# A change to a kernel

A Trainium2 kernel in Tile for eight cores. Each change is traced through the code before it is run; then its result is given, and at the end why.

## The inputs

From the reference program:

~~~python
kernel_name = 'mk_prb_d2_jaxref_r4_b72f57'
~~~

The reference program's inputs, by name, type and shape, before any split over the cores:

~~~text
L0_attn_x: bfloat16 [4, 512, 512]
L0_attn_Wq: bfloat16 [512, 512]
L0_attn_bq: bfloat16 [512]
L0_attn_Wk: bfloat16 [512, 128]
L0_attn_bk: bfloat16 [128]
L0_attn_Wv: bfloat16 [512, 128]
L0_attn_bv: bfloat16 [128]
L0_attn_Wo: bfloat16 [128, 512]
L0_attn_bo: bfloat16 [512]
L0_ffn_w_gate: bfloat16 [512, 8]
L0_ffn_w1: bfloat16 [8, 512, 1024]
L0_ffn_w3: bfloat16 [8, 512, 1024]
L0_ffn_w2: bfloat16 [8, 1024, 512]
L1_attn_w_qkv: bfloat16 [512, 1536]
L1_attn_w_out: bfloat16 [512, 512]
L1_ffn_w_fc: bfloat16 [1280, 512]
L1_ffn_w_proj: bfloat16 [512, 1280]
~~~

## The kernel

This version passes the check below. Parts that the changes do not touch are left out, as marked.

~~~python
# ... lines 1 to 3 stand in the diff
import concourse.bass as bass
from concourse.replica_groups import get_cc_xor_peer_info, get_hbm_peer
OP = mybir.AluOpType
AF = mybir.ActivationFunctionType
AX = mybir.AxisListType
BF = mybir.dt.bfloat16
F32 = mybir.dt.float32
U32 = mybir.dt.uint32
CAP = 96
FT = 266
NEG = -1.0e30
GROUPS = [list(range(8))]
SC = 1.0 / float(np.sqrt(np.float32(32.0)))
def input_shard_spec():
    ab = ("core_a", "core_b")
    e8 = ("core_a", "core_b", "hbm")
    return {
        "L0_attn_x": (ab, None, None),
        "L0_ffn_w1": (e8, None, None),
        "L0_ffn_w3": (e8, None, None),
        "L0_ffn_w2": (e8, None, None),
    }
def _tables():
    bf = ml_dtypes.bfloat16
    i = np.arange(128)
    ident = np.eye(128)
# ... lines 30 to 32 left out
    iota = np.broadcast_to(np.arange(CAP)[None, :], (128, CAP))
    cb = np.concatenate([ident, stri, iota, tri_t], axis=1).astype(bf)
# ... lines 35 to 38 left out
    ft = np.zeros((2, 128, FT), np.float32)
    mt = np.zeros((2, 128, 768), np.float32)
    for h in range(2):
        for t, ti in enumerate((h, 3 - h, 1 - h, 2 + h)):
            ft[h, :, t * 64:(t + 1) * 64] = cs[ti]
        ft[h, :, 256] = h
        ft[h, :, 257] = 1 - h
        ft[h, :, 258:266] = np.arange(8)
        mt[h, :, 128:256] = tri_add
        mt[h, :, 640:768] = tri_add
        if h == 0:
            mt[h, :, 0:128] = NEG
        else:
            mt[h, :, 256:384] = NEG
    return cb, ft, mt.astype(bf)
def kernel(tc, ins, outs):
    nc = tc.nc
    out = outs[0]
    PE, V, S, G, SP = nc.tensor, nc.vector, nc.scalar, nc.gpsimd, nc.sync
    pid = SP.partition_id()
    hb = pid % 2
    cb_np, ft_np, mt_np = _tables()
    cb_d = nc.inline_tensor(cb_np, name="cb_d")
    ft_d = nc.inline_tensor(ft_np, name="ft_d")
    mt_d = nc.inline_tensor(mt_np, name="mt_d")
    def after(dma, first):
        tc.add_manual_dep(dma.ins, first.ins.name,
                          mybir.DependencyInfo(mybir.DependencyClass.Sync, mybir.DependencyReason.DATA),
                          reason="load behind the exchange")
    def order(later, first):
        tc.add_manual_dep(later.ins, first.ins.name,
# ... lines 70 to 129 stand in the diff
        G.memset(spad[:], 0.0)
        onesf = per.tile([128, 128], F32, name="onesf")
        G.memset(onesf[:], 1.0)
        st = per.tile([128, 4, 6], F32, name="st")
        mv = per.tile([128, 4, 2], F32, name="mv")
# ... lines 135 to 153 stand in the diff
                PE.transpose(p[:, c * 128:(c + 1) * 128], x[:, t, c * 128:(c + 1) * 128], ident)
            eng(xT[:, t, 0:4].rearrange("p c n -> p (c n)"), p[:, 0:512])
        pg = mm_ps()
        for c in range(4):
            PE.matmul(pg[:, 0:8], ones[:], wgt[:, c, :], start=c == 0, stop=c == 3)
# ... lines 159 to 166 stand in the diff
            for c in range(4):
                PE.matmul(pg2[:, 8 * t:8 * t + 8], xT[:, t, c, :], wgt[:, c, :], start=c == 0, stop=c == 3)
        lg = per.tile([128, 2, 8], F32, name="lg")
        for t in range(2):
            V.scalar_tensor_tensor(lg[:, t, :], csg[:], nmu[:, t:t + 1], pg2[:, 8 * t:8 * t + 8], OP.mult, OP.add)
            V.tensor_scalar(lg[:, t, :], lg[:, t, :], rstd[:, t:t + 1], None, OP.mult)
        th = per.tile([128, 2, 8], F32, name="th")
        S.activation(th[:], lg[:], AF.Tanh, scale=1.0 / 30.0)
        mx = per.tile([128, 2, 8], F32, name="mx")
        ix = per.tile([128, 2, 8], U32, name="ix")
        ixf = per.tile([128, 2, 2], F32, name="ixf")
        mk = per.tile([128, 2, 8], BF, name="mk")
        m0 = per.tile([128, 2, 8], F32, name="m0")
        for t in range(2):
            V.max_with_indices(mx[:, t, :], ix[:, t, :], th[:, t, :])
        V.tensor_copy(ixf[:], ix[:, :, 0:2])
        for t in range(2):
            V.tensor_scalar(m0[:, t, :], io8, ixf[:, t, 0:1], None, OP.is_equal)
            V.scalar_tensor_tensor(mk[:, t, :], io8, ixf[:, t, 1:2], m0[:, t, :], OP.is_equal, OP.add)
        pp = mm_ps()
        PE.matmul(pp[:, 0:8], stri, mk[:, 0, :], start=True, stop=True)
        PE.matmul(pp[:, 8:16], ones[:], mk[:, 0, :], start=True, stop=False)
# ... lines 189 to 195 stand in the diff
            PE.transpose(p[:, t * 128:(t + 1) * 128], spad[:, t, :], ident)
        V.tensor_copy(xT[:, :, 4, :], p[:, 0:512].rearrange("p (t n) -> p t n", t=4))
        pcs = mm_ps()
        for c in range(4):
            PE.matmul(pcs[:, 0:256], ones[:], wall[:, c, 128:384], start=c == 0, stop=c == 3)
        S.copy(rpad[0:1, 128:384], pcs[0:1, 0:256])
        qk = per.tile([128, 4, 256], F32, name="qk")
        vv = per.tile([128, 4, 128], BF, name="vv")
        def project(t, lo, hi):
            p = mm_ps()
            for c in range(4):
                PE.matmul(p[:, lo:hi], xT[:, t, c, :], wall[:, c, lo:hi], start=c == 0, stop=False)
            PE.matmul(p[:, lo:hi], xT[:, t, 4, :], rpad[:, lo:hi], start=False, stop=True)
            return p
        for t in (2, 3, 0, 1):
            p = project(t, 128, 384)
            S.activation(qk[:, t, 128:256], p[:, 128:256], AF.Copy, scale=rstd[:, t:t + 1])
            S.activation(vv[:, t, :], p[:, 256:384], AF.Copy, scale=rstd[:, t:t + 1])
        posm = per.tile([128, 16], F32, name="posm")
        V.scalar_tensor_tensor(posm[:], pp[:, 0:16], 1.0, mk[:].rearrange("p t e -> p (t e)"), OP.add, OP.mult)
        posb = per.tile([128, 2, 8], BF, name="posb")
        V.tensor_scalar(posb[:].rearrange("p t e -> p (t e)"), posm[:], -1.0, None, OP.add)
        oh = per.tile([128, 2, 8, CAP], BF, name="oh")
        xn = per.tile([128, 2, 512], BF, name="xn")
        for t in range(2):
            V.tensor_scalar(xn[:, t, :], x[:, t, :], mv[:, t, 0:1], rstd[:, t:t + 1], OP.subtract, OP.mult)
        for (t, hf, eng) in ((0, 0, V), (1, 0, V), (0, 1, V), (1, 1, V)):
            es = slice(4 * hf, 4 * hf + 4)
            ohl = eng.tensor_tensor(oh[:, t, es], iota.unsqueeze(1).broadcast_to([128, 4, CAP]),
                              posb[:, t, es].unsqueeze(2).broadcast_to([128, 4, CAP]), OP.is_equal)
        snd = per.tile([128, 8, 4, CAP], BF, name="snd")
        for hf in range(2):
            for c in range(4):
                p = mm_ps()
                for t in range(2):
                    PE.matmul(p[:, 0:4 * CAP], xn[:, t, c * 128:(c + 1) * 128], oh[:, t, 4 * hf:4 * hf + 4, :],
                              start=t == 0, stop=t == 1)
                dst = snd[:, 4 * hf:4 * hf + 4, c, :]
                src = p[:, 0:4 * CAP].rearrange("p (e s) -> p e s", e=4)
                if c % 2 == 0:
                    V.tensor_copy(dst, src)
                else:
                    S.copy(dst, src)
        rx = per.tile([128, 8, 4, CAP], BF, name="rx")
        with tc.collective(replica_groups=GROUPS, shared_outs=[rx[:]], sems=1) as cc:
            (sem,) = cc.sems
            inc = cc.remote_dma_broadcast_einops(rx[:], snd[:], remote_sem=sem, rearrange="R p S c f -> S p R c f")
            cc.wait_inc(sem, inc, acquire=[rx[:]])
        fq = per.tile([128, 4, 4, 2, 32], F32, name="fq", tag="bs")
        with nc.allow_low_precision(reason="folded query weight is a bf16 matmul operand"):
            w5 = wq[:].rearrange("p c (h g d) -> p (c h) g d", h=4, g=4)
            fq4 = fq[:].rearrange("p c h g d -> p (c h) g d")
            G.tensor_tensor(fq4, w5[:, :, 0:2, :], w5[:, :, 2:4, :], OP.add)
            for c in range(4):
                G.tensor_tensor(wall[:, c, 0:128].rearrange("p (h d) -> p h d", h=4), fq[:, c, :, 0, :], fq[:, c, :, 1, :], OP.add)
# ... lines 251 to 263 stand in the diff
        sm = per.tile([128, 2], F32, name="sm")
        for t in range(2):
            S.activation(ex[:, t, :], th[:, t, :], AF.Exp, scale=30.0, bias=nm[:, t:t + 1], accum_out=sm[:, t:t + 1])
        V.reciprocal(sm[:], sm[:])
        V.tensor_scalar(sm[:], sm[:], 0.5, None, OP.mult)
        wg = per.tile([128, 2, 8], F32, name="wg")
# ... lines 270 to 279 stand in the diff
            ta = wk.tile([128, nh, 2, 16], F32, name=f"ta{h0}")
# ... lines 281 to 287 stand in the diff
        nmx = per.tile([128, 8], F32, name="nmx")
        sme = per.tile([128, 2, 4], F32, name="sme")
        pA = per.tile([128, 4, 256], BF, name="pA")
        pB = per.tile([128, 4, 512], BF, name="pB")
        pT = per.tile([128, 4, 6, 128], BF, name="pT")
        ysb = per.tile([128, 2, 128], BF, name="ysb")
# ... lines 294 to 299 stand in the diff
                PE.transpose(p[:, t * 128:(t + 1) * 128], qr[:, t, 0:4, :].rearrange("p h d -> p (h d)"), ident)
            for t in range(4):
                s = 2 + slot[t]
                PE.transpose(p[:, s * 128:(s + 1) * 128], qr[:, t, 4:8, :].rearrange("p h d -> p (h d)"), ident)
            V.tensor_copy(qT[:].rearrange("p t n -> p (t n)"), p[:, 0:256])
            V.tensor_copy(kT[:].rearrange("p t n -> p (t n)"), p[:, 256:768])
            yield
            for t in range(2):
                mask, keys, pr_ = (mka, kTf[:, 128:384], pA) if t == 0 else (mkb, kTf, pB)
                n = 256 if t == 0 else 512
                for hh in range(2):
                    for h in (2 * hh, 2 * hh + 1):
                        o = 4 * t + h
                        p = mm_ps()
                        PE.matmul(p[:, 0:n], ident, mask, start=True, stop=False)
                        PE.matmul(p[:, 0:n], qT[32 * h:32 * h + 32, t, :], keys[32 * h:32 * h + 32, :], start=False, stop=True)
                        V.tensor_reduce(nmx[:, o:o + 1], p[:, 0:n], AX.X, OP.max)
                        V.tensor_scalar(nmx[:, o:o + 1], nmx[:, o:o + 1], -SC, None, OP.mult)
                        S.activation(pr_[:, h, :], p[:, 0:n], AF.Exp, scale=SC, bias=nmx[:, o:o + 1], accum_out=sme[:, t, h:h + 1])
                    yield
            V.reciprocal(sme[:], sme[:])
            for h in range(4):
                p = tr_ps()
                for b in range(2):
                    PE.transpose(p[:, b * 128:(b + 1) * 128], pA[:, h, b * 128:(b + 1) * 128], ident)
                for b in range(4):
                    PE.transpose(p[:, (2 + b) * 128:(3 + b) * 128], pB[:, h, b * 128:(b + 1) * 128], ident)
                if h % 2 == 0:
                    V.tensor_copy(pT[:, h].rearrange("p t n -> p (t n)"), p[:, 0:768])
                else:
                    S.copy(pT[:, h].rearrange("p t n -> p (t n)"), p[:, 0:768])
                if h % 2 == 1:
                    yield
            kt_tile = [3, 2, 0, 1]
            py = mm_ps()
            for t in range(2):
                blocks = [(0, 2), (1, 0)] if t == 0 else [(2 + b, kt_tile[b]) for b in range(4)]
                for h in range(4):
                    for n, (b, kt) in enumerate(blocks):
                        PE.matmul(py[:, t * 128 + h * 32:t * 128 + h * 32 + 32], pT[:, h, b, :], vv[:, kt, h * 32:h * 32 + 32],
                                  start=n == 0, stop=n == len(blocks) - 1)
            V.tensor_tensor(ysb[:].rearrange("p t (h d) -> p (t h) d", h=4), py[:, 0:256].rearrange("p (g d) -> p g d", d=32),
                            sme[:].rearrange("p t h -> p (t h)").unsqueeze(2).broadcast_to([128, 8, 32]), OP.mult)
            yield
            p = tr_ps()
            for t in range(2):
                PE.transpose(p[:, t * 128:(t + 1) * 128], ysb[:, t, :], ident)
            V.tensor_copy(yT[:].rearrange("p t n -> p (t n)"), p[:, 0:256])
            yield
            for t in range(2):
                p = mm_ps()
                PE.matmul(p[:], yT[:, t, :], wo[:], start=True, stop=False)
                PE.matmul(p[:], ones[:], bo[:], start=False, stop=True)
                V.tensor_tensor(xa[:, t, :], p[:], x[:, t, :], OP.add)
            yield
# ... lines 355 to 380 stand in the diff
        wpj = per.tile([128, 4, 1280], BF, name="wpj")
        wqkv = per.tile([128, 4, 1536], BF, name="wqkv")
        wout = per.tile([128, 4, 512], BF, name="wout")
        for (dst, src_) in ((w2, ins["L0_ffn_w2"][0]), (wfc, ins["L1_ffn_w_fc"]), (wpj, ins["L1_ffn_w_proj"]),
                            (wqkv, ins["L1_attn_w_qkv"]), (wout, ins["L1_attn_w_out"])):
            after(SP.dma_start(out=dst[:], in_=src_[:, :].rearrange("(c p) n -> p c n", p=128)), gate)
        ow = per.tile([128, 2, 8, CAP], BF, name="ow")
        owT = per.tile([CAP, 8, 2, 128], BF, name="owT")
        for t in range(2):
            G.tensor_tensor(ow[:, t], oh[:, t], wg[:, t, :].unsqueeze(2).broadcast_to([128, 8, CAP]), OP.mult)
            p = tr_ps()
            for e in range(8):
                PE.transpose(p[0:CAP, e * 128:(e + 1) * 128], ow[:, t, e, :], ident)
            S.copy(owT[:, :, t, :], p[0:CAP, :].rearrange("p (e n) -> p e n", e=8))
        asum = per.tile([128, 2, 4], F32, name="asum")
        for (w, j) in ((wfc, 0), (wpj, 1)):
            wf = w[:].rearrange("p c n -> p (c n)")
            for q in range(4):
                junk = wk.tile([128, 1280], BF, name="junk")
                with nc.allow_low_precision(reason="discarded elementwise output"):
                    S.activation(junk[:], wf[:, q * 1280:(q + 1) * 1280], AF.Abs, accum_out=asum[:, j, q:q + 1])
        am = per.tile([128, 2], F32, name="am")
        thr = per.tile([128, 2], F32, name="thr")
        nthr = per.tile([128, 2], F32, name="nthr")
        fsc = per.tile([128, 1], F32, name="fsc")
        pm = mm_ps()
        PE.matmul(pm[:, 0:8], onesf[:], asum[:].rearrange("p j q -> p (j q)"), start=True, stop=True)
        V.tensor_reduce(am[:], pm[:, 0:8].rearrange("p (j q) -> p j q", j=2), AX.X, OP.add)
        V.tensor_scalar(am[:], am[:], 1.0 / 655360.0, 1e-5, OP.mult, OP.max)
        V.tensor_scalar(thr[:], am[:], 0.7, None, OP.mult)
        V.tensor_scalar(nthr[:], am[:], -0.7, None, OP.mult)
        V.tensor_tensor(fsc[:], am[:, 0:1], am[:, 0:1], OP.mult)
        V.tensor_tensor(fsc[:], fsc[:], am[:, 1:2], OP.mult)
        for (w, j) in ((wfc, 0), (wpj, 1)):
            wf = w[:].rearrange("p c n -> p (c n)")
            for q in range(8):
                ws = wf[:, q * 640:(q + 1) * 640]
# ... lines 418 to 530 stand in the diff
                    rows = slice(64 * jj + 32 * j2, 64 * jj + 32 * j2 + 32)
                    PE.matmul(pa[:, j2, 0:256], kvo[rows, 0, m, 0:128], q1[rows, m, :], start=True, stop=True)
                    PE.matmul(pa[:, j2, 256:384], kvo[rows, 0, m, 128:256], q1[rows, m, 128:256], start=True, stop=True)
                S.activation(peo[:, m, 2 * jj:2 * jj + 2, :], pa[:, :, 0:384], AF.Exp, scale=SC)
# ... lines 535 to 543 stand in the diff
                    rows = slice(64 * jj + 32 * j2, 64 * jj + 32 * j2 + 32)
                    PE.matmul(pa[:, j2, 0:128], kvp[rows, 0, m, 0:128], q1[rows, m, 128:256], start=True, stop=True)
# ... lines 546 to 551 stand in the diff
                    rows = slice(32 * j, 32 * j + 32)
                    hc = slice(m * 128 + 32 * j, m * 128 + 32 * j + 32)
                    def lw(v, o):
                        return v[:, hc] if isv == 0 else o
                    pz = po[rows, isv]
                    PE.matmul(pz[:, 0:256], lw(vo[:, 0], ones[:, 0:32]), peo[:, m, j, 0:256], start=True, stop=False)
                    PE.matmul(pz[:, 128:256], lw(vo[:, 1], ones[:, 0:32]), peo[:, m, j, 256:384], start=False, stop=False)
                    PE.matmul(pz[:, 128:256], lw(vp[:, 0], ones[:, 0:32]), pep[:, m, j, 0:128], start=False, stop=False)
                    PE.matmul(pz[:, 0:128], lw(vs[:, 0], of[:, 0, :]), pep[:, m, j, 128:256], start=False, stop=False)
                    PE.matmul(pz[:, 128:256], lw(vs[:, 1], of[:, 1, :]), pep[:, m, j, 128:256], start=False, stop=True)
# ... lines 562 to 604 stand in the diff
~~~

## The check

Each version is built for the chip and then run in the instruction-level simulator with its race detector on. The run must end, and the outputs must be finite and agree with the reference within bounds. A version can fail by a data race, a semaphore race, a deadlock, NaN or inf, wrong values, a read of memory that it has not written, or a refusal by the build. The simulator fills memory that was never written with NaN and refuses most reads of bytes that still belong to an earlier tile. Tile gives a tile its slot at its first write; tiles of one tag take their slots in the order in which the code first writes them, while other ready work may be reordered; a deadlock over slots is found when the kernel is built. The race detector takes semaphore waits and drains, with what follows from them, as order. Queue order serves between TensorE's matmuls and transposes, except in the row-tile case below; on another engine it does not order a compute instruction's write after an earlier compute instruction's read, whatever the distance. It also counts as data races, when nothing orders them, two engines on one PSUM bank and 32-partition quadrant, reads included; two matmuls from different row tiles of one tiling mode into one bank and quadrant; and two Pool instructions in which different Q7 cores both read or both write the same 16 partitions, the cores being counted from each operand's start partition. A wait on an engine's compute instruction covers its earlier compute instructions. Most reads of SBUF or PSUM bytes last written under another tensor's name are refused, padding included.

## Change 1, to the kernel above

~~~diff
--- before.py
+++ after.py
@@ -1,3 +1,4 @@
+import contextlib
 import numpy as np
 import ml_dtypes
 from concourse import mybir
@@ -70,60 +71,55 @@
                           mybir.DependencyInfo(mybir.DependencyClass.NoSync, mybir.DependencyReason.DATA),
                           reason="issue order")
         return later
+    PEO = {mybir.EngineType.PE}
     with tc.sbuf_pool(name="per", bufs=1) as per, \
             tc.sbuf_pool(name="wk", bufs=2) as wk, \
-            tc.psum_pool(name="ps", bufs=3) as psp, \
             tc.psum_pool(name="pt", bufs=2) as ptp:
-        half = [None, 1]
-        def pair_ps():
-            return psp.tile([128, 2, 512], F32, name="a")
+        singles = contextlib.ExitStack()
+        psp = singles.enter_context(tc.psum_pool(name="ps", bufs=6))
         def mm_ps():
-            if half[1] == 1:
-                half[0], half[1] = pair_ps(), 0
-            else:
-                half[1] = 1
-            return half[0][:, half[1], :]
+            return psp.tile([128, 512], F32, name="a")
         def tr_ps():
             return ptp.tile([128, 1024], BF, name="t")
         x = per.tile([128, 4, 512], BF, name="x")
         x_in = ins["L0_attn_x"]
         offs = [hb * 128, 384 - hb * 128, 128 - hb * 128, 256 + hb * 128]
-        for t in range(2):
-            SP.dma_start(out=x[:, t, :], in_=x_in[0, bass.ds(offs[t], 128), :])
         cb = per.tile([128, 384 + CAP], BF, name="cb")
         S.dma_start(out=cb[:], in_=cb_d[:, :])
         ident, stri, iota, tri_t = cb[:, 0:128], cb[:, 128:256], cb[:, 256:256 + CAP], cb[:, 256 + CAP:384 + CAP]
         wgt = per.tile([128, 4, 8], BF, name="wgt")
         S.dma_start(out=wgt[:], in_=ins["L0_ffn_w_gate"][:, :].rearrange("(c p) n -> p c n", p=128))
-        ft = per.tile([128, FT], F32, name="ft")
-        SP.dma_start(out=ft[:], in_=ft_d[bass.ds(hb, 1), :, :].rearrange("o p n -> p (o n)"))
-        for t in range(2, 4):
+        for t in range(4):
             SP.dma_start(out=x[:, t, :], in_=x_in[0, bass.ds(offs[t], 128), :])
-        flg = ft[:, 256:258]
-        io8 = ft[:, 258:266]
         wall = per.tile([128, 4, 384], BF, name="wall")
         wq = per.tile([128, 4, 512], BF, name="wq")
-        S.dma_start(out=wall[:, :, 128:256], in_=ins["L0_attn_Wk"][:, :].rearrange("(c p) n -> p c n", p=128))
-        S.dma_start(out=wall[:, :, 256:384], in_=ins["L0_attn_Wv"][:, :].rearrange("(c p) n -> p c n", p=128))
-        SP.dma_start(out=wq[:], in_=ins["L0_attn_Wq"][:, :].rearrange("(c p) n -> p c n", p=128))
         rpad = per.tile([128, 384], BF, name="rpad")
         V.memset(rpad[:], 0.0)
         bq = per.tile([128, 512], BF, name="bq")
         bo = per.tile([128, 512], BF, name="bo")
         V.memset(bo[:], 0.0)
+        dmy = per.tile([128, 4], F32, name="dmy")
+        V.memset(dmy[:], 1.0)
+        S.dma_start(out=rpad[32:33, 128:256], in_=ins["L0_attn_bk"][:].rearrange("(o n) -> o n", o=1))
+        S.dma_start(out=rpad[32:33, 256:384], in_=ins["L0_attn_bv"][:].rearrange("(o n) -> o n", o=1))
+        S.activation(dmy[:], dmy[:], AF.Sqrt)
+        SP.dma_start(out=wall[:, :, 128:256], in_=ins["L0_attn_Wk"][:, :].rearrange("(c p) n -> p c n", p=128))
+        SP.dma_start(out=wall[:, :, 256:384], in_=ins["L0_attn_Wv"][:, :].rearrange("(c p) n -> p c n", p=128))
+        ft = per.tile([128, FT], F32, name="ft")
+        SP.dma_start(out=ft[:], in_=ft_d[bass.ds(hb, 1), :, :].rearrange("o p n -> p (o n)"))
+        flg = ft[:, 256:258]
+        io8 = ft[:, 258:266]
+        w13 = per.tile([128, 2, 4, 1024], BF, name="w13")
+        w1, w3 = w13[:, 0], w13[:, 1]
+        SP.dma_start(out=w1, in_=ins["L0_ffn_w1"][0].rearrange("(c p) n -> p c n", p=128))
+        SP.dma_start(out=w3, in_=ins["L0_ffn_w3"][0].rearrange("(c p) n -> p c n", p=128))
+        SP.dma_start(out=wq[:], in_=ins["L0_attn_Wq"][:, :].rearrange("(c p) n -> p c n", p=128))
         SP.dma_start(out=bq[32:33, :], in_=ins["L0_attn_bq"][:].rearrange("(o n) -> o n", o=1))
-        SP.dma_start(out=rpad[32:33, 128:256], in_=ins["L0_attn_bk"][:].rearrange("(o n) -> o n", o=1))
-        SP.dma_start(out=rpad[32:33, 256:384], in_=ins["L0_attn_bv"][:].rearrange("(o n) -> o n", o=1))
         SP.dma_start(out=bo[0:1, :], in_=ins["L0_attn_bo"][:].rearrange("(o n) -> o n", o=1))
         mt = per.tile([128, 768], BF, name="mt")
         SP.dma_start(out=mt[:], in_=mt_d[bass.ds(hb, 1), :, :].rearrange("o p n -> p (o n)"))
         mka, mkb = mt[:, 0:256], mt[:, 256:768]
-        w13 = per.tile([128, 2, 4, 1024], BF, name="w13")
-        w1, w3 = w13[:, 0], w13[:, 1]
-        SP.dma_start(out=w1, in_=ins["L0_ffn_w1"][0].rearrange("(c p) n -> p c n", p=128))
-        SP.dma_start(out=w3, in_=ins["L0_ffn_w3"][0].rearrange("(c p) n -> p c n", p=128))
         wo = per.tile([128, 512], BF, name="wo")
-        SP.dma_start(out=wo[:], in_=ins["L0_attn_Wo"][:, :])
         ones = per.tile([128, 128], BF, name="ones")
         V.memset(ones[:], 1.0)
         spad = per.tile([128, 4, 128], BF, name="spad")
@@ -135,19 +131,16 @@
         rstd = per.tile([128, 4], F32, name="rstd")
         nmu = per.tile([128, 4], F32, name="nmu")
         sd = per.tile([128, 4], F32, name="sd")
-        dmy = per.tile([128, 4], F32, name="dmy")
         xT = per.tile([128, 4, 5, 128], BF, name="xT")
         csg = per.tile([128, 8], F32, name="csg")
-        def stats(a, b, behind=None):
-            for t in range(a, b):
-                i1 = V.bn_stats(st[:, t, :], x[:, t, :])
-                if behind is not None:
-                    order(i1, behind)
+        def stats():
+            for t in range(4):
+                V.bn_stats(st[:, t, :], x[:, t, :])
                 V.bn_aggr(mv[:, t, :], st[:, t, :])
-            V.tensor_scalar(sd[:, a:b], mv[:, a:b, 1], 1e-5, None, OP.add)
-            S.activation(sd[:, a:b], sd[:, a:b], AF.Sqrt)
-            V.tensor_scalar(nmu[:, a:b], mv[:, a:b, 0], -1.0, None, OP.mult)
-            return V.reciprocal(rstd[:, a:b], sd[:, a:b])
+            V.tensor_scalar(sd[:], mv[:, :, 1], 1e-5, None, OP.add)
+            S.activation(sd[:], sd[:], AF.Sqrt)
+            V.tensor_scalar(nmu[:], mv[:, :, 0], -1.0, None, OP.mult)
+            V.reciprocal(rstd[:], sd[:])
         def transpose_x(t, eng):
             p = tr_ps()
             for c in range(4):
@@ -159,8 +152,7 @@
         transpose_x(0, S.copy)
         transpose_x(1, S.copy)
         V.tensor_copy(csg[:], pg[:, 0:8])
-        rs01 = stats(0, 2)
-        stats(2, 4, rs01)
+        stats()
         S.activation(dmy[:], sd[:], AF.Tanh)
         pg2 = mm_ps()
         for t in range(2):
@@ -189,7 +181,7 @@
         PE.matmul(pp[:, 8:16], stri, mk[:, 1, :], start=False, stop=True)
         V.tensor_copy(spad[:, :, 0], nmu[:])
         V.tensor_copy(spad[:, :, 32], sd[:])
-        transpose_x(2, V.tensor_copy)
+        transpose_x(2, S.copy)
         transpose_x(3, S.copy)
         p = tr_ps()
         for t in range(4):
@@ -251,13 +243,6 @@
             rq = V.tensor_reduce(rpad[32:33, 0:128].rearrange("p (h d) -> p h d", h=4),
                                  bq[32:33, :].rearrange("p (h g d) -> p h d g", h=4, g=4), AX.X, OP.add)
         order(rq, ohl)
-        pcs = mm_ps()
-        for c in range(4):
-            PE.matmul(pcs[:, 0:128], ones[:], wall[:, c, 0:128], start=c == 0, stop=c == 3)
-        S.copy(rpad[0:1, 0:128], pcs[0:1, 0:128])
-        for t in range(2):
-            p = project(t, 0, 128)
-            S.activation(qk[:, t, 0:128], p[:, 0:128], AF.Copy, scale=rstd[:, t:t + 1])
         nm = per.tile([128, 2], F32, name="nm")
         order(V.tensor_scalar(nm[:], mx[:, :, 0], -30.0, None, OP.mult), ohl)
         ex = per.tile([128, 2, 8], F32, name="ex")
@@ -270,10 +255,9 @@
         for t in range(2):
             V.scalar_tensor_tensor(wg[:, t, :], ex[:, t, :], sm[:, t:t + 1], mk[:, t, :], OP.mult, OP.mult)
         qr = per.tile([128, 4, 8, 32], BF, name="qr")
-        for t in (2, 3, 0, 1):
-            h0, eng = (0, V) if t < 2 else (4, G)
-            nh = 8 - h0
-            v5 = qk[:, t, h0 * 32:256].rearrange("p (h d two) -> p h d two", d=16, two=2)
+        def rope(eng, t, h0, h1):
+            nh = h1 - h0
+            v5 = qk[:, t, h0 * 32:h1 * 32].rearrange("p (h d two) -> p h d two", d=16, two=2)
             x1_ = v5[:, :, :, 0].unsqueeze(2).broadcast_to([128, nh, 2, 16])
             x2_ = v5[:, :, :, 1].unsqueeze(2).broadcast_to([128, nh, 2, 16])
             tab = ft[:, t * 64:(t + 1) * 64].rearrange("p (a b d) -> p a b d", a=2, b=2)
@@ -281,7 +265,9 @@
             tb = wk.tile([128, nh, 2, 16], F32, name=f"tb{h0}")
             eng.tensor_tensor(ta[:], x1_, tab[:, 0].unsqueeze(1).broadcast_to([128, nh, 2, 16]), OP.mult)
             eng.tensor_tensor(tb[:], x2_, tab[:, 1].unsqueeze(1).broadcast_to([128, nh, 2, 16]), OP.mult)
-            eng.tensor_tensor(qr[:, t, h0:8, :].rearrange("p h (b d) -> p h b d", b=2), ta[:], tb[:], OP.add)
+            eng.tensor_tensor(qr[:, t, h0:h1, :].rearrange("p h (b d) -> p h b d", b=2), ta[:], tb[:], OP.add)
+        for t in (2, 3, 0, 1):
+            rope(G, t, 4, 8)
         qT = per.tile([128, 2, 128], BF, name="qT")
         kT = per.tile([128, 4, 128], BF, name="kT")
         kTf = kT[:].rearrange("p t n -> p (t n)")
@@ -294,6 +280,17 @@
         yT = per.tile([128, 2, 128], BF, name="yT")
         xa = per.tile([128, 2, 512], F32, name="xa")
         def attention():
+            pcs = mm_ps()
+            for c in range(4):
+                PE.matmul(pcs[:, 0:128], ones[:], wall[:, c, 0:128], start=c == 0, stop=c == 3)
+            S.copy(rpad[0:1, 0:128], pcs[0:1, 0:128])
+            yield
+            for t in range(2):
+                p = project(t, 0, 128)
+                S.activation(qk[:, t, 0:128], p[:, 0:128], AF.Copy, scale=rstd[:, t:t + 1])
+                rope(V, t, 0, 4)
+            yield
+            yield
             slot = [2, 3, 1, 0]
             p = tr_ps()
             for t in range(2):
@@ -355,26 +352,26 @@
         hT = per.tile([128, 8, CAP // 16, 8, 16], BF, name="hT")
         gate = None
         att = attention()
-        with tc.manual_schedule(engines={mybir.EngineType.PE}):
-            for _ in range(2):
-                next(att, None)
+        with tc.manual_schedule(engines=PEO):
             for hf in range(2):
                 for i in range(8):
-                    pq = pair_ps()
+                    pq = [mm_ps(), mm_ps()]
                     for (j, w) in ((0, w1), (1, w3)):
                         for c in range(4):
-                            PE.matmul(pq[:, j, 0:4 * CAP], w[:, c, i * 128:(i + 1) * 128], rx[:, 4 * hf:4 * hf + 4, c, :],
+                            PE.matmul(pq[j][:, 0:4 * CAP], w[:, c, i * 128:(i + 1) * 128], rx[:, 4 * hf:4 * hf + 4, c, :],
                                       start=c == 0, stop=c == 3)
                     sl = wk.tile([128, 4 * CAP], F32, name="sl")
-                    S.activation(sl[:], pq[:, 0, 0:4 * CAP], AF.Tanh, scale=0.5)
+                    S.activation(sl[:], pq[0][:, 0:4 * CAP], AF.Tanh, scale=0.5)
                     su = wk.tile([128, 4 * CAP], F32, name="su")
-                    V.scalar_tensor_tensor(su[:], sl[:], 1.0, pq[:, 0, 0:4 * CAP], OP.add, OP.mult)
+                    V.scalar_tensor_tensor(su[:], sl[:], 1.0, pq[0][:, 0:4 * CAP], OP.add, OP.mult)
                     last = V.tensor_tensor(hT[:, i, :, 4 * hf:4 * hf + 4, :].rearrange("p t r q -> p r t q"),
                                            su[:].rearrange("p (r t q) -> p r t q", r=4, q=16),
-                                           pq[:, 1, 0:4 * CAP].rearrange("p (r t q) -> p r t q", r=4, q=16), OP.mult)
+                                           pq[1][:, 0:4 * CAP].rearrange("p (r t q) -> p r t q", r=4, q=16), OP.mult)
                     if gate is None:
                         gate = last
-                    next(att, None)
+                        after(SP.dma_start(out=wo[:], in_=ins["L0_attn_Wo"][:, :]), gate)
+                    if 8 * hf + i >= 2:
+                        next(att, None)
         S.activation(dmy[:, 0:2], sl[:, 0:2], AF.Sqrt, scale=0.0)
         w2 = per.tile([128, 8, 512], BF, name="w2")
         wfc = per.tile([128, 10, 512], BF, name="wfc")
@@ -418,113 +415,125 @@
                 lt = wk.tile([128, 640], BF, name="lt")
                 V.tensor_scalar(lt[:], ws, nthr[:, j:j + 1], None, OP.is_lt)
                 V.tensor_scalar(ws, ws, thr[:, j:j + 1], None, OP.is_gt)
-                G.tensor_tensor(ws, ws, lt[:], OP.subtract)
+                lsub = (V if j == 0 else G).tensor_tensor(ws, ws, lt[:], OP.subtract)
         NT = CAP // 16
         ys = [per.tile([128, 4, 512], BF, name="ys0", tag="xT"), per.tile([128, 2, 512], BF, name="ys1", tag="xn")]
-        for t in range(NT):
-            p = mm_ps()
-            for i in range(8):
-                PE.matmul(p[:], hT[:, i, t].rearrange("p r q -> p (r q)"), w2[:, i, :], start=i == 0, stop=i == 7)
-            if t % 2 == 0:
-                V.tensor_copy(ys[t // 4][:, t % 4, :], p[:])
-            else:
-                S.copy(ys[t // 4][:, t % 4, :], p[:])
-        z = per.tile([CAP, 8, 512], BF, name="z")
-        with tc.collective(replica_groups=GROUPS, shared_outs=[z[:]], sems=2) as cc:
-            incs = [cc.remote_dma_broadcast_einops(z[lo:hi], ys[n][:], remote_sem=cc.sems[n],
-                                                   rearrange="R (S q) t f -> S (t q) R f")
-                    for n, (lo, hi) in enumerate(((0, 64), (64, 96)))]
-            for n, (lo, hi) in enumerate(((0, 64), (64, 96))):
-                cc.wait_inc(cc.sems[n], incs[n], acquire=[z[lo:hi]])
         fcT = per.tile([128, 4, 1280], BF, name="fcT", tag="w13")
         pjT = per.tile([128, 10, 512], BF, name="pjT")
-        for k2 in range(5):
-            p = tr_ps()
-            for kk in range(2):
-                for c in range(4):
-                    PE.transpose(p[:, (kk * 4 + c) * 128:(kk * 4 + c + 1) * 128], wfc[:, 2 * k2 + kk, c * 128:(c + 1) * 128], ident)
-            for kk in range(2):
-                dst = fcT[:, :, (2 * k2 + kk) * 128:(2 * k2 + kk + 1) * 128]
-                src = p[:, kk * 512:(kk + 1) * 512].rearrange("p (c n) -> p c n", c=4)
-                if kk == 0:
-                    V.tensor_copy(dst, src)
-                else:
-                    S.copy(dst, src)
-        for k2 in range(5):
-            p = tr_ps()
-            for kk in range(2):
-                for c in range(4):
-                    PE.transpose(p[:, (kk * 4 + c) * 128:(kk * 4 + c + 1) * 128],
-                                 wpj[:, c, (2 * k2 + kk) * 128:(2 * k2 + kk + 1) * 128], ident)
-            dst = pjT[:, 2 * k2:2 * k2 + 2, :].rearrange("p k n -> p (k n)")
-            if k2 % 2 == 0:
-                V.tensor_copy(dst, p[:])
-            else:
-                S.copy(dst, p[:])
+        z = per.tile([CAP, 8, 512], BF, name="z")
         xx = per.tile([128, 2, 512], F32, name="xx", tag="wq")
-        for t in range(2):
-            p = mm_ps()
-            for e in range(8):
-                PE.matmul(p[:], owT[:, e, t, :], z[:, e, :], start=e == 0, stop=e == 7)
-            V.tensor_tensor(xx[:, t, :], p[:], xa[:, t, :], OP.add)
         st1 = per.tile([128, 2, 6], F32, name="st1")
         mv1 = per.tile([128, 2, 2], F32, name="mv1")
         rs1 = per.tile([128, 2], F32, name="rs1")
         xn1 = per.tile([128, 2, 512], BF, name="xn1")
         x1T = per.tile([128, 4, 256], BF, name="x1T")
-        for t in range(2):
-            V.bn_stats(st1[:, t, :], xx[:, t, :])
-            V.bn_aggr(mv1[:, t, :], st1[:, t, :])
-            V.tensor_scalar(rs1[:, t:t + 1], mv1[:, t, 1:2], 1e-5, None, OP.add)
-            S.activation(rs1[:, t:t + 1], rs1[:, t:t + 1], AF.Sqrt)
-            V.reciprocal(rs1[:, t:t + 1], rs1[:, t:t + 1])
-            V.tensor_scalar(xn1[:, t, :], xx[:, t, :], mv1[:, t, 0:1], rs1[:, t:t + 1], OP.subtract, OP.mult)
-            p = tr_ps()
-            for c in range(4):
-                PE.transpose(p[:, c * 128:(c + 1) * 128], xn1[:, t, c * 128:(c + 1) * 128], ident)
-            V.tensor_copy(x1T[:, :, t * 128:(t + 1) * 128], p[:, 0:512].rearrange("p (c n) -> p c n", c=4))
-        S.activation(dmy[:, 0:2], rs1[:], AF.Exp, scale=0.0)
         kvo = per.tile([128, 2, 4, 256], BF, name="kvo", tag="snd")
         kvp = per.tile([128, 2, 4, 256], BF, name="kvp", tag="pB")
         q1 = per.tile([128, 4, 256], BF, name="q1")
         qs = per.tile([128, 4, 256], BF, name="qs")
-        for m in range(4):
-            p = mm_ps()
-            for c in range(4):
-                PE.matmul(p[:, 0:256], wqkv[:, c, 512 + m * 128:512 + (m + 1) * 128], x1T[:, c, :], start=c == 0, stop=c == 3)
-            V.tensor_copy(kvo[:, 0, m, :], p[:, 0:256])
         vo = kvo[:, 1].rearrange("p c n -> p (c n)").rearrange("p (t n) -> p t n", t=2)
         vp = kvp[:, 1].rearrange("p c n -> p (c n)").rearrange("p (t n) -> p t n", t=2)
-        for t in range(2):
-            p = mm_ps()
-            for c in range(4):
-                PE.matmul(p[:], x1T[:, c, t * 128:(t + 1) * 128], wqkv[:, c, 1024:1536], start=c == 0, stop=c == 3)
-            S.copy(vo[:, t, :], p[:])
-        nbr_inc = [None]
-        with tc.collective(replica_groups=GROUPS, shared_outs=[kvp[:]], sems=2, stream="pair") as cc:
-            for arm in tc.SwitchCoreId([mybir.EngineType.Pool], n=128):
-                nb = get_hbm_peer(arm.pa)
-                nbr_inc[0] = nb.peer_dma_mask.bit_count()
+        of = per.tile([128, 2, 32], BF, name="of")
+        with tc.manual_schedule(engines=PEO):
+            for t in range(NT):
+                p = mm_ps()
+                for i in range(8):
+                    PE.matmul(p[:], hT[:, i, t].rearrange("p r q -> p (r q)"), w2[:, i, :], start=i == 0, stop=i == 7)
+                if t % 2 == 0:
+                    V.tensor_copy(ys[t // 4][:, t % 4, :], p[:])
+                else:
+                    S.copy(ys[t // 4][:, t % 4, :], p[:])
+            with tc.collective(replica_groups=GROUPS, shared_outs=[z[:]], sems=2) as cc:
+                incs = []
+                for n, (lo, hi) in enumerate(((0, 64), (64, 96))):
+                    incs.append(cc.remote_dma_broadcast_einops(z[lo:hi], ys[n][:], remote_sem=cc.sems[n],
+                                                               rearrange="R (S q) t f -> S (t q) R f"))
+                    order(cc.last_trigger, lsub)
+                for n, (lo, hi) in enumerate(((0, 64), (64, 96))):
+                    cc.wait_inc(cc.sems[n], incs[n], acquire=[z[lo:hi]])
+            for k2 in range(5):
+                p = tr_ps()
+                for kk in range(2):
+                    for c in range(4):
+                        PE.transpose(p[:, (kk * 4 + c) * 128:(kk * 4 + c + 1) * 128], wfc[:, 2 * k2 + kk, c * 128:(c + 1) * 128], ident)
+                dst = fcT[:, :, 2 * k2 * 128:(2 * k2 + 2) * 128].rearrange("p c (k n) -> p c k n", k=2)
+                src = p[:].rearrange("p (k c n) -> p c k n", k=2, c=4)
+                if k2 % 2 == 0:
+                    V.tensor_copy(dst, src)
+                else:
+                    S.copy(dst, src)
+            for t in range(2):
+                p = mm_ps()
+                for e in range(8):
+                    PE.matmul(p[:], owT[:, e, t, :], z[:, e, :], start=e == 0, stop=e == 7)
+                V.tensor_tensor(xx[:, t, :], p[:], xa[:, t, :], OP.add)
+                V.bn_stats(st1[:, t, :], xx[:, t, :])
+                V.bn_aggr(mv1[:, t, :], st1[:, t, :])
+                V.tensor_scalar(rs1[:, t:t + 1], mv1[:, t, 1:2], 1e-5, None, OP.add)
+                S.activation(rs1[:, t:t + 1], rs1[:, t:t + 1], AF.Sqrt)
+                V.reciprocal(rs1[:, t:t + 1], rs1[:, t:t + 1])
+                V.tensor_scalar(xn1[:, t, :], xx[:, t, :], mv1[:, t, 0:1], rs1[:, t:t + 1], OP.subtract, OP.mult)
+            S.activation(dmy[:, 0:2], rs1[:], AF.Exp, scale=0.0)
+            def project_transposes(a, b):
+                for k2 in range(a, b):
+                    p = tr_ps()
+                    for kk in range(2):
+                        for c in range(4):
+                            PE.transpose(p[:, (kk * 4 + c) * 128:(kk * 4 + c + 1) * 128],
+                                         wpj[:, c, (2 * k2 + kk) * 128:(2 * k2 + kk + 1) * 128], ident)
+                    S.copy(pjT[:, 2 * k2:2 * k2 + 2, :].rearrange("p k n -> p (k n)"), p[:])
+            def norm_transpose(t):
+                p = tr_ps()
+                for c in range(4):
+                    PE.transpose(p[:, c * 128:(c + 1) * 128], xn1[:, t, c * 128:(c + 1) * 128], ident)
+                V.tensor_copy(x1T[:, :, t * 128:(t + 1) * 128], p[:, 0:512].rearrange("p (c n) -> p c n", c=4))
+            def values(t):
+                p = mm_ps()
+                for c in range(4):
+                    PE.matmul(p[:], x1T[:, c, t * 128:(t + 1) * 128], wqkv[:, c, 1024:1536], start=c == 0, stop=c == 3)
+                S.copy(vo[:, t, :], p[:])
+            project_transposes(0, 3)
+            norm_transpose(0)
+            values(0)
+            norm_transpose(1)
+            for m in range(4):
+                p = mm_ps()
+                for c in range(4):
+                    PE.matmul(p[:, 0:256], wqkv[:, c, 512 + m * 128:512 + (m + 1) * 128], x1T[:, c, :], start=c == 0, stop=c == 3)
+                V.tensor_copy(kvo[:, 0, m, :], p[:, 0:256])
+            values(1)
+            nbr_inc = [None]
+            with tc.collective(replica_groups=GROUPS, shared_outs=[kvp[:]], sems=2, stream="pair") as cc:
+                for arm in tc.SwitchCoreId([mybir.EngineType.Pool], n=128):
+                    nb = get_hbm_peer(arm.pa)
+                    nbr_inc[0] = nb.peer_dma_mask.bit_count()
+                    for n in range(2):
+                        cc.remote_dma(kvp[:, n], kvo[:, n], remote_sem=cc.sems[n], pid=nb.peer_pid,
+                                      routing_id=nb.peer_routing_id, dma_engine_mask=nb.peer_dma_mask)
                 for n in range(2):
-                    cc.remote_dma(kvp[:, n], kvo[:, n], remote_sem=cc.sems[n], pid=nb.peer_pid,
-                                  routing_id=nb.peer_routing_id, dma_engine_mask=nb.peer_dma_mask)
-            for n in range(2):
-                cc.wait_inc(cc.sems[n], nbr_inc[0], acquire=[kvp[:, n]])
-        for m in range(4):
-            p = mm_ps()
-            for c in range(4):
-                PE.matmul(p[:, 0:256], wqkv[:, c, m * 128:(m + 1) * 128], x1T[:, c, :], start=c == 0, stop=c == 3)
-            V.tensor_copy(q1[:, m, :], p[:, 0:256])
-        for t in range(2):
-            G.tensor_scalar(qs[:, :, t * 128:(t + 1) * 128], q1[:, :, t * 128:(t + 1) * 128], flg[:, t:t + 1], None, OP.mult)
+                    cc.wait_inc(cc.sems[n], nbr_inc[0], acquire=[kvp[:, n]])
+            for m in range(4):
+                p = mm_ps()
+                for c in range(4):
+                    PE.matmul(p[:, 0:256], wqkv[:, c, m * 128:(m + 1) * 128], x1T[:, c, :], start=c == 0, stop=c == 3)
+                V.tensor_copy(q1[:, m, :], p[:, 0:256])
+                for t in range(2):
+                    V.tensor_scalar(qs[:, m, t * 128:(t + 1) * 128], p[:, t * 128:(t + 1) * 128], flg[:, t:t + 1], None, OP.mult)
+            project_transposes(3, 5)
+            for t in range(2):
+                V.tensor_scalar(of[:, t, :], ones[:, 0:32], flg[:, t:t + 1], None, OP.mult)
+        singles.close()
+        pairs = contextlib.ExitStack()
+        pairp = pairs.enter_context(tc.psum_pool(name="pp", bufs=3, reuse_waits="tile"))
+        def pair_ps():
+            return pairp.tile([128, 2, 512], F32, name="b")
         oT = per.tile([128, 4, 256], BF, name="oT")
         peo = per.tile([128, 4, 4, 384], BF, name="peo", tag="hT")
         pep = per.tile([128, 4, 4, 256], BF, name="pep", tag="z")
         vs = per.tile([128, 2, 512], BF, name="vs")
-        of = per.tile([128, 2, 32], BF, name="of")
-        for t in range(2):
-            G.tensor_scalar(of[:, t, :], ones[:, 0:32], flg[:, t:t + 1], None, OP.mult)
-        for m in range(4):
+        r2 = per.tile([128, 10, 256], BF, name="r2", tag="rx")
+        bs = per.tile([128, 2, 512], F32, name="bs")
+        def own_scores(m):
             for jj in range(2):
                 pa = pair_ps()
                 for j2 in range(2):
@@ -535,9 +544,7 @@
             for t in range(2):
                 blk = peo[:, m, :, 256 * t:256 * t + 128]
                 V.tensor_tensor(blk, blk, tri_t.unsqueeze(1).broadcast_to([128, 4, 128]), OP.mult)
-        for t in range(2):
-            V.tensor_scalar(vs[:, t, :], vp[:, t, :], flg[:, t:t + 1], None, OP.mult)
-        for m in range(4):
+        def peer_scores(m):
             for jj in range(2):
                 pa = pair_ps()
                 for j2 in range(2):
@@ -546,6 +553,7 @@
                     PE.matmul(pa[:, j2, 128:256], kvp[rows, 0, m, 0:128], qs[rows, m, 0:128], start=True, stop=False)
                     PE.matmul(pa[:, j2, 128:256], kvp[rows, 0, m, 128:256], qs[rows, m, 128:256], start=False, stop=True)
                 S.activation(pep[:, m, 2 * jj:2 * jj + 2, :], pa[:, :, 0:256], AF.Exp, scale=SC)
+        def attend(m):
             po = pair_ps()
             for isv in (0, 1):
                 for j in range(4):
@@ -562,43 +570,66 @@
             rc = wk.tile([128, 256], F32, name="rc")
             V.reciprocal(rc[:], po[:, 1, 0:256])
             V.tensor_tensor(oT[:, m, :], po[:, 0, 0:256], rc[:], OP.mult)
-        r2 = per.tile([128, 10, 256], BF, name="r2", tag="rx")
-        for k2 in range(5):
-            p = mm_ps()
-            for kk in range(2):
-                k = 2 * k2 + kk
+        def feed_up(k0, k1):
+            p = pair_ps()
+            pf = p[:].rearrange("p b n -> p (b n)")
+            for k in range(k0, k1):
+                o = (k - k0) * 256
                 for c in range(4):
-                    PE.matmul(p[:, kk * 256:(kk + 1) * 256], fcT[:, c, k * 128:(k + 1) * 128], x1T[:, c, :], start=c == 0, stop=c == 3)
-            V.tensor_scalar(r2[:, 2 * k2:2 * k2 + 2, :].rearrange("p k n -> p (k n)"), p[:], 0.0, None, OP.max)
-            G.tensor_tensor(r2[:, 2 * k2:2 * k2 + 2, :], r2[:, 2 * k2:2 * k2 + 2, :], r2[:, 2 * k2:2 * k2 + 2, :], OP.mult)
-        bs = per.tile([128, 2, 512], F32, name="bs")
-        for t in range(2):
-            pf = mm_ps()
+                    PE.matmul(pf[:, o:o + 256], fcT[:, c, k * 128:(k + 1) * 128], x1T[:, c, :], start=c == 0, stop=c == 3)
+            n = (k1 - k0) * 256
+            rr = wk.tile([128, 1024], BF, name="rr", tag="junk")
+            V.tensor_scalar(rr[:, 0:n], pf[:, 0:n], 0.0, None, OP.max)
+            G.tensor_tensor(r2[:, k0:k1, :].rearrange("p k n -> p (k n)"), rr[:, 0:n], rr[:, 0:n], OP.mult)
+        def feed_down(t):
+            p = pair_ps()
             for k in range(10):
-                PE.matmul(pf[:], r2[:, k, t * 128:(t + 1) * 128], pjT[:, k, :], start=k == 0, stop=k == 9)
-            V.scalar_tensor_tensor(bs[:, t, :], pf[:], fsc[:, 0:1], xx[:, t, :], OP.mult, OP.add)
-        fin = per.tile([128, 2, 512], BF, name="fin", tag="xn1")
-        ev = [per.tile([128, 7, 512], BF, name="ev0", tag="w2"), per.tile([128, 7, 512], BF, name="ev1", tag="wfc")]
-        for t in range(2):
-            p = mm_ps()
-            for m in range(4):
-                PE.matmul(p[:], oT[:, m, t * 128:(t + 1) * 128], wout[:, m, :], start=m == 0, stop=m == 3)
-            V.tensor_tensor(fin[:, t, :], p[:], bs[:, t, :], OP.add)
+                PE.matmul(p[:, 0, :], r2[:, k, t * 128:(t + 1) * 128], pjT[:, k, :], start=k == 0, stop=k == 9)
+            V.scalar_tensor_tensor(bs[:, t, :], p[:, 0, :], fsc[:, 0:1], xx[:, t, :], OP.mult, OP.add)
+        with tc.manual_schedule(engines=PEO):
+            own_scores(0)
+            feed_up(0, 4)
+            own_scores(1)
+            feed_up(4, 8)
+            own_scores(2)
+            feed_up(8, 10)
+            own_scores(3)
+            for t in range(2):
+                V.tensor_scalar(vs[:, t, :], vp[:, t, :], flg[:, t:t + 1], None, OP.mult)
+            peer_scores(0)
+            feed_down(0)
+            peer_scores(1)
+            attend(0)
+            peer_scores(2)
+            feed_down(1)
+            attend(1)
+            peer_scores(3)
+            attend(2)
+            attend(3)
+            fin = per.tile([128, 2, 512], BF, name="fin", tag="xn1")
+            ev = [per.tile([128, 8, 512], BF, name="ev0", tag="w2"), per.tile([128, 8, 512], BF, name="ev1", tag="wfc")]
+            for t in range(2):
+                p = pair_ps()
+                for m in range(4):
+                    PE.matmul(p[:, 0, :], oT[:, m, t * 128:(t + 1) * 128], wout[:, m, :], start=m == 0, stop=m == 3)
+                V.tensor_tensor(fin[:, t, :], p[:, 0, :], bs[:, t, :], OP.add)
+        for t in range(2):
             with tc.collective(replica_groups=GROUPS, shared_outs=[ev[t][:]], sems=1, stream=f"out{t}") as cc:
                 (sem,) = cc.sems
                 for arm in tc.SwitchCoreId([mybir.EngineType.Pool], n=128):
                     r = arm.logical % 8
                     if r:
                         to = get_cc_xor_peer_info(arm.logical, r)
-                        cc.remote_dma(ev[t][:, r - 1], fin[:, t], remote_sem=sem, pid=to.peer_pid,
+                        cc.remote_dma(ev[t][:, r ^ t], fin[:, t], remote_sem=sem, pid=to.peer_pid,
                                       routing_id=to.peer_routing_id, dma_engine_mask=to.peer_dma_mask)
                     else:
-                        total = sum(get_cc_xor_peer_info(arm.logical + s, s).peer_dma_mask.bit_count() for s in range(1, 8))
+                        total = sum(get_cc_xor_peer_info(arm.logical + q, q).peer_dma_mask.bit_count() for q in range(1, 8))
                         cc.wait_entry_barrier(synchronizes=[])
                         cc.wait_inc(sem, total, acquire=[ev[t][:]])
-        with tc.If(pid < 1):
-            for t in range(2):
-                for r in range(8):
-                    b, h = r // 2, r % 2
-                    ti = h if t == 0 else 3 - h
-                    SP.dma_start(out=out[b, ti * 128:(ti + 1) * 128, :], in_=fin[:, t, :] if r == 0 else ev[t][:, r - 1, :])
+            with tc.If(pid < 1):
+                lo = 256 * t
+                SP.dma_start(out=out[0, 128 * (3 * t):128 * (3 * t) + 128, :], in_=fin[:, t, :])
+                SP.dma_start(out=out[0, 128 * (1 + t):128 * (1 + t) + 128, :], in_=ev[t][:, 1 - t, :])
+                for b in range(1, 4):
+                    SP.dma_start(out=out[b, lo:lo + 256, :].rearrange("(h p) f -> p h f", p=128), in_=ev[t][:, 2 * b:2 * b + 2, :])
+        pairs.close()
~~~

### Trace

1. Hunks, in order.
 - `import contextlib`.
 - PSUM: `psp` becomes `bufs=6` single-bank tiles of tag "a", entered after `pt` through an `ExitStack`; `half` and the old `pair_ps` go.
 - Loads are reordered; `bk`, `bv` move to S, `Wk`, `Wv` to SP; `dmy` is created early with a memset and a Sqrt; the `wo` load leaves the prologue.
 - `stats()` covers four tiles at once; `transpose_x(2)` evacuates on S.
 - The query projection moves into `attention()`; `rope(eng, t, h0, h1)` replaces the loop (tags `ta0`, `tb0`, `ta4`, `tb4`).
 - MoE loop: `pq` is two singles; `wo` is loaded behind `gate`; `next(att)` starts at trip 2.
 - Ternary subtract for j=0 goes to V; `lsub` orders the triggers.
 - The second phase is under `manual_schedule`, with `fcT`, `pjT`, `xx`, `x1T`, `kvo`, `qs`, `of` rewritten.
 - `singles.close()`, then pool `pp`, 3 tiles of two banks.
 - Layer-1 attention and feed-forward become functions interleaved on PE; `rr` shares tag "junk".
 - `ev` has 8 slots, index `r ^ t`; output DMAs run per t.

2. PSUM space. `pt` tiles are 1024×2 = 2048 bytes, one bank, two of them. `ps` is 6×512×4 = 6 banks. Total 8. After `singles.close()`, `pp` is 3×2 banks = 6, again 8. Pools are entered `pt`, `ps`, then `ps` closes and `pp` opens, so the stack order holds. Does a `pp` tile overwrite a single still being read? Each tile's release depends on all its accessors, and a `pp` tile lies over two former single slots. `reuse_waits="tile"` names how those waits are formed; its definition is not printed, so this stays a small residue rather than a finding.

3. Does a tile outlive six singles? `pp` (the routing counts) is followed by `pcs` and four `project` tiles, five more, and `posm` reads `pp` next. The sixth later tile is the first of the `snd` loop; the reader of `pp` precedes it and needs no later tile. In the MoE loop a trip takes two singles and the generator at most a few, each read before the next `yield`. `py` is written and read by `ysb` before its `yield`. No tile waits on its own successor.

4. Prologue. `V.memset(rpad[:], 0.0)` precedes `S.dma_start(out=rpad[32:33, 128:256]...)`, an overlap that Tile orders. `V.memset(dmy[:], 1.0)` precedes the in-place Sqrt, so Sqrt reads 1.0. `ft` is loaded before its views `io8` and `flg` are read. `bo` row 0 follows its memset. `stats` writes all of `mv`, then `sd[:]` from `mv[:, :, 1]`, both [128,4], then `rstd`; every column read later is written.

5. Generator count. Yields: one after `pcs`, two after the projections, one after `qT`/`kT` (4 so far: 1, 2, 3, 4), four in the score loops (8), two in the `pT` loop (10), after `ysb` (11), after `yT` (12), after each whole `xa` loop (13). Calls: `8 * hf + i >= 2` holds for 2 through 15, so 14 calls. Call 13 runs the `xa` segment, call 14 ends the generator. Nothing is left unexecuted.

6. `wo`. It is first read in call 13, at trip 14; its load is written at trip 0, when `gate is None`. The load waits on `gate`, a V instruction of trip 0 that needs only `rx`. No cycle: the matmul on `wo` is far later in PE's order.

7. Query path. `rpad[32:33, 0:128]` comes from `rq`, `rpad[0:1, 0:128]` from the S copy, other rows from the memset. `project(t, 0, 128)` writes `p[:, 0:128]`. `rope(V, t, 0, 4)` writes `qr[:, t, 0:4]` for t = 0, 1, and `rope(G, t, 4, 8)` writes heads 4 to 7 for all four tiles. The readers are `qr[:, t, 0:4]` for two t and `qr[:, t, 4:8]` for four. Unwritten heads 0 to 3 of tiles 2 and 3 are not read. `xT` is now read later, but `ys0`, with tag "xT", is first written after that in program order.

8. Collective and `lsub`. The last `lsub` is j=1, q=7, on G. It needs `nthr`, `thr`, and so `pm`, `asum`, and the weights; none depends on `z`. The NoSync edge therefore delays the triggers without a cycle. `V.tensor_tensor(ws, ws, lt[:], OP.subtract)` has both inputs from partition 0, legal on V.

9. `fcT` layout. Transposes put block (kk, c) at column (kk·4+c)·128; source view is `"p (k c n) -> p c k n"`, destination `"p c (k n) -> p c k n"` from column 256·k2. For k2=4 this covers 1024:1280 of 1280. Three free dims match. `pjT`: `project_transposes(0, 3)` and `(3, 5)` cover k = 0 to 9 before `feed_down`.

10. `qs` is now from PSUM: `qs[:, m, t*128...] = p * flg[:, t]`, same column pairing as before, one PSUM tensor input plus a pointer scalar. `q1` and `qs` both read `p` on V, one engine, so no bank conflict. PE writes and V reads are separated by Tile's waits. `of` on V reads `ones` and `flg`, both written.

11. PE order on the 3 pairs. `own_scores(m)` writes two pairs, each freed by one S Exp. `feed_up(0, 4)` fills 4×256 = 1024 columns over two banks; the second group's start clears bits of a finished group, and data stays. V reads to `rr`, G squares into `r2`. `feed_up(8, 10)` uses 512. Could G stall in the pair collective while PE needs `rr` freed? The peer's transfer reads its `kvo`, which PE produced before any `feed_up`, so the wait likely ends.

12. Row tiles: in `own_scores`, j2 picks both the row tile and the bank, so two row tiles meet in one bank only when a slot is reused, after an S or V read of the earlier tile has been waited for. `feed_up` with 128 rows obeys the same slot wait. `attend` groups lie in separate bank × quadrant pairs, as j picks the quadrant and `isv` the bank; the Trainium skill (PSUM page) makes the clearing local to those, so no group loses its bits.

13. Tag sizes. `ev0` is 8×512×2 = 8192 bytes against `w2` 8192; `ev1` 8192 against `wfc` 10240; `rr` 2048 against `junk` 2560; `ta0` shrinks from 1024 to 512. SBUF does not grow.

14. Output slots. t=0: r → slot r, 1 to 7. t=1: 1→0, 2→3, 3→2, 6→7, 7→6. Sender r has b=r//2, h=r%2, tile h for t=0 and 3−h for t=1. For t=1, b=1: slot 2 holds r=3, tile 2, row 256 = `lo`; slot 3 holds r=2, tile 3, row 384. b=3: slots 6, 7 hold r=7, 6, again tiles 2, 3. Batch 0: `fin` goes to row 0 and row 384; `ev[0][:, 1]` to row 128, `ev[1][:, 0]` to row 256. All correct. The unwritten slot (0 for t=0, 1 for t=1) is never read by a DMA.

15. Does the first `tc.If` between the two output collectives hang anything? Core 0 waits for seven senders of `out0`; none waits on `out1` before sending `out0`. `total` only renames its loop variable. Each collective has its own `stream` and semaphore.

16. Weighing: slots, indices, generator length and tags all close. The riskiest new access is the first `pp` tile over banks of the closed singles pool, closed by the tile releases depending on every accessor; the meaning of `reuse_waits` and the collectives inside `manual_schedule` are the remaining doubts. The forecast is a pass.

Verdict before the run: it passes the check (chance of passing: 77 in 100).

### Result

The version passed the check.

## Why change 1 passed

A near version read memory that it had not written, or went out of bounds:

~~~text
concourse.bass_interp.WorkerFailure: Worker process crashed during simulation: 1 (exit code 1), 2 (exit code 1), 3 (exit code 1), 4 (exit code 1), 5 (exit code 1), 6 (exit code 1), 7 (exit code 1), 8 (exit code 1)
Worker 1 raised RuntimeError: Attempt to read data for sbuf tensor wo_141 (id: 18) accessed memory that's uninitialized
(The other workers' errors are in this exception's `raised`, and on stderr.)
~~~

From that version to this one:

~~~diff
--- before.py
+++ after.py
@@ -370,4 +370,5 @@
                     if gate is None:
                         gate = last
+                        after(SP.dma_start(out=wo[:], in_=ins["L0_attn_Wo"][:, :]), gate)
                     if 8 * hf + i >= 2:
                         next(att, None)
@@ -378,5 +379,4 @@
         wqkv = per.tile([128, 4, 1536], BF, name="wqkv")
         wout = per.tile([128, 4, 512], BF, name="wout")
-        after(SP.dma_start(out=wo[:], in_=ins["L0_attn_Wo"][:, :]), gate)
         for (dst, src_) in ((w2, ins["L0_ffn_w2"][0]), (wfc, ins["L1_ffn_w_fc"]), (wpj, ins["L1_ffn_w_proj"]),
                             (wqkv, ins["L1_attn_w_qkv"]), (wout, ins["L1_attn_w_out"])):
~~~

The change removes `SP.dma_start(out=wo[:], in_=ins["L0_attn_Wo"][:, :])` from the prologue and issues it later, behind `gate`. Its first reader is `PE.matmul(p[:], yT[:, t, :], wo[:], start=True, stop=False)`, inside the `attention()` generator. That matmul is traced when the thirteenth `next(att, None)` runs, which with `if 8 * hf + i >= 2:` is trip 14 of the sixteen in the MoE loop.

In this version the load is written in trip 0, under `if gate is None:`, so it stands before the reader in the code. Tile tracks dependencies as instructions are traced, so the matmul gets a true read-after-write edge on the DMA.

In the near version the same `after(SP.dma_start(...), gate)` line stood after the loop, beside `wout`. The matmul was then traced first, with no writer of `wo` to wait for, and the later DMA was ordered after it as a write after a read. The message names the result: `sbuf tensor wo_141` "accessed memory that's uninitialized". The only difference between the two versions is the place of that line. The deciding rule, that a read depends only on writers already traced, comes from the language's description of dependency tracking and agrees with the message.

On a chip. No chip run of this version is shown, and a pass in the simulator leaves that open.

The trace in hindsight. The forecast was right. Step 6 decided it, resting on step 5's count, which is right: 1, 2, 1, 4, 2, 1, 1 and 1 yields make 13, and call 13 is trip 14, with trips counted from 0. Step 6 is false only in "needs only `rx`": `gate` also needs `w1` and `w3`, from which `pq` is computed; there is still no cycle.

Step 11 reaches the right end, though `cc.wait_inc` itself does not hold G: it only declares the coming count, and later accesses of `kvp` wait for it.

Step 13 holds: `ev0` and `ev1` each go from 7168 to 8192 bytes, but inside slots of 8192 and 10240, so the slots do not grow; `rr`, 2048, fits 2560.

Step 2 left `reuse_waits` open and step 16 the collectives inside `manual_schedule`; the pass settles both for the simulator.

To carry over. When a load is moved out of the prologue of a Tile kernel, find the first traced reader, counting generator calls if it sits in one, and check that the load is written before it in the code.
